# A change to a kernel

A Trainium2 kernel in raw Bass. Each change is traced through the code before it is run; then its result is given, and at the end why.

## The inputs

From the reference program:

~~~python
kernel_name = 'mk_seq_postln_d1_jaxref_r8_549e9b'
_drawn_inputs = setup_inputs
def setup_inputs(seed: int=0):
    np.random.seed(seed)
    _w = jnp.asarray
    def _L0_attn_setup():
        import jax, jax.numpy as jnp
        import numpy as np
        HEAD_NUM = 16
        NEG_BIG = 1000000.0
        key = jax.random.key(seed)
        ks = jax.random.split(key, 5)
        E = 128
        B, S = (1, 512)
        x = jax.random.normal(ks[0], (B, S, E), dtype=jnp.float32)
        W1 = jax.random.normal(ks[1], (E, 3 * E), dtype=jnp.float32) * (1.0 / np.sqrt(E))
        b1 = jax.random.normal(ks[2], (3 * E,), dtype=jnp.float32) * 0.02
        Wp = jax.random.normal(ks[3], (E, E), dtype=jnp.float32) * (1.0 / np.sqrt(E))
        bp = jax.random.normal(ks[4], (E,), dtype=jnp.float32) * 0.02
        return {'x': x, 'W1': W1, 'b1': b1, 'Wp': Wp, 'bp': bp}
    _L0_attn_in = _L0_attn_setup()
    def _L0_ffn_setup():
        import jax, jax.numpy as jnp
        import numpy as np
        DIM = 128
        def _reference_tuple_inner(x, W_r, W_k, W_v, mu_r, mu_k):
            B, T, C = x.shape
            x_prev = jnp.concatenate([jnp.zeros((B, 1, C), x.dtype), x[:, :-1, :]], axis=1)
            xr = mu_r * x + (1.0 - mu_r) * x_prev
            xk = mu_k * x + (1.0 - mu_k) * x_prev
            r = jax.nn.sigmoid(jnp.einsum('btc,dc->btd', xr, W_r))
            k = jnp.einsum('btc,dc->btd', xk, W_k)
            k_act = jnp.square(jax.nn.relu(k))
            out = r * jnp.einsum('btc,dc->btd', k_act, W_v)
            new_state = x[:, -1, :]
            return (out, new_state)
        key = jax.random.key(seed)
        ks = jax.random.split(key, 6)
        B, T, C = (8, 256, DIM)
        x = jax.random.normal(ks[0], (B, T, C), dtype=jnp.float32)
        s = 1.0 / np.sqrt(C)
        W_r = jax.random.uniform(ks[1], (C, C), jnp.float32, -s, s)
        W_k = jax.random.uniform(ks[2], (C, C), jnp.float32, -s, s)
        W_v = jax.random.uniform(ks[3], (C, C), jnp.float32, -s, s)
        mu_r = jax.random.uniform(ks[4], (C,), jnp.float32)
        mu_k = jax.random.uniform(ks[5], (C,), jnp.float32)
        return {'x': x, 'W_r': W_r, 'W_k': W_k, 'W_v': W_v, 'mu_r': mu_r, 'mu_k': mu_k}
    _L0_ffn_in = _L0_ffn_setup()
    _d = {'L0_attn_x': _L0_attn_in['x'], 'L0_attn_W1': _L0_attn_in['W1'], 'L0_attn_b1': _L0_attn_in['b1'], 'L0_attn_Wp': _L0_attn_in['Wp'], 'L0_attn_bp': _L0_attn_in['bp'], 'L0_ffn_W_r': _L0_ffn_in['W_r'], 'L0_ffn_W_k': _L0_ffn_in['W_k'], 'L0_ffn_W_v': _L0_ffn_in['W_v'], 'L0_ffn_mu_r': _L0_ffn_in['mu_r'], 'L0_ffn_mu_k': _L0_ffn_in['mu_k']}
    _x0 = _d['L0_attn_x']
    _d['L0_attn_x'] = jax.random.normal(jax.random.fold_in(jax.random.key(seed), 1), (16, 512, 128), dtype=_x0.dtype)
    del _x0
    return _d
def setup_inputs(seed=0):
    import zlib
    import numpy as np
    out = dict(_drawn_inputs(seed))
    spreads = {}
    factors = {'L0_attn_b1': 3.065, 'L0_attn_bp': 2.784, 'L0_ffn_W_r': 3.182, 'L0_ffn_mu_r': 6.298}
    for name, (base, spread) in spreads.items():
        noise = np.random.default_rng([zlib.crc32(name.encode()), seed]).standard_normal(out[name].shape)
        drawn = base * np.exp(spread * noise) if base else spread * noise
        out[name] = jnp.asarray(drawn.astype(out[name].dtype))
    for name, factor in factors.items():
        out[name] = (out[name] * factor).astype(out[name].dtype)
    return out
~~~

## The kernel

This version passes the check below. Parts that the changes do not touch are left out, as marked.

~~~python
from contextlib import ExitStack
import concourse.bass as bass
from concourse import mybir
F32 = mybir.dt.float32
BF16 = mybir.dt.bfloat16
ACT = mybir.ActivationFunctionType
ALU = mybir.AluOpType
AX_X = mybir.AxisListType.X
P = 128
BATCH, SEQ, E = 16, 512, 128
HEADS, DH = 16, 8
PAIRS = HEADS // 2
BLK = 64
NBLK = SEQ // BLK
TT = SEQ // P
CHUNKS = NBLK // 2 + 1
GROUPS = 2 * CHUNKS
QUARTET = 4
TERMS = 6 * DH
MROWS = 2
LEADING = 3 * DH
PARTS = 3
EPS = 1e-5
MASKED = -1e30
SCALE = DH ** -0.5
C_IDENT, C_DUP, C_MASK, C_END = 0, 128, 256, 320
OFFSET = {"X": 3, "A": 2, "S": 1, "T": 0, "D": -1, "E": -2}
FIRST_STEP, LOOP_FROM, LOOP_TO, LAST_STEP = -3, 2, 12, 17
SPARE_USES = {
    (0, 0): ("A", "xT"), (0, 1): ("A", "q"),
    (1, 0): ("T", "max1"), (1, 1): ("A", "k"),
    (2, 0): ("E", "hT"), (2, 1): ("D", "sums0"),
# ... lines 33 to 38 left out
def is_static(b):
    return isinstance(b, int)
def active(stage, b):
    return not is_static(b) or 0 <= b + OFFSET[stage] < BATCH
def before(stage, b):
    n = b + OFFSET[stage]
    return min(max(n, 0), BATCH) if is_static(b) else n
def spare_before(b, name=None):
    n = 0
    for stage in ("A", "S", "T", "D", "E"):
        uses = sum(s == stage for s, _ in SPARE_USES.values())
        n = n + uses * before(stage, b)
    for _, (stage, use) in sorted(SPARE_USES.items()):
        if use == name:
            break
        if name is not None and active(stage, b):
            n = n + 1
    return n
def last_use(b, name):
    stage = next(s for s, use in SPARE_USES.values() if use == name)
    return spare_before(b - 1, name) + (1 if active(stage, b - 1) else 0)
def max_chunk(c):
    if c == 0 or c == CHUNKS - 1:
        return [(NBLK - 1 - c, 0, BLK * (NBLK - c))]
    return [(NBLK - 1 - c, 0, BLK * (NBLK - c)), (c - 1, BLK * (NBLK - c), BLK * c)]
def exp_chunk(c):
    if c == 0 or c == CHUNKS - 1:
        return [(c, 0, SEQ - BLK * c)]
    return [(c, 0, SEQ - BLK * c), (NBLK - c, SEQ - BLK * c, BLK * c)]
def block_program(nc, x, W1, b1, Wp, bp, Wr, Wk, Wv, mu_r, mu_k, consts, out):
    with ExitStack() as ctx:
        def sb(name, shape, dt=F32):
            return ctx.enter_context(nc.sbuf_tensor(name, shape, dt))
        def ps(name, shape):
            return ctx.enter_context(nc.psum_tensor(name, shape, F32))
        def sem(name):
            return ctx.enter_context(nc.semaphore(name))
        cst = sb("cst", [P, C_END])
        ident = cst[:, C_IDENT:C_IDENT + P]
        dup = sb("dup", [BLK, P], BF16)
        qmask = sb("qmask", [BLK, BLK], BF16)
        w1 = sb("w1", [E, 3 * E])
        w1p = sb("w1p", [E, 3, E])
        wff = sb("wff", [E, 3, E])
        wffT = sb("wffT", [E, 3, E])
        wp = sb("wp", [E, E])
        rows = sb("rows", [1, 4 * E])
        rowsp = sb("rowsp", [1, 3, E])
# ... lines 87 to 92 left out
        xT = sb("xT", [P, 2, SEQ])
        qk_rest = sb("qk_rest", [P, 2, SEQ])
        qk_parts = sb("qk_parts", [P, 2 * PARTS, SEQ], BF16)
        qop = sb("qop", [P, 2, PAIRS, SEQ], BF16)
        kop = sb("kop", [P, 2, PAIRS, SEQ], BF16)
        vop = sb("vop", [P, 2, NBLK, 4, DH, PAIRS])
        rowmax = sb("rowmax", [P, 2, PAIRS, NBLK])
        negmax = sb("negmax", [QUARTET * NBLK, P])
        negmax_parts = sb("negmax_parts", [QUARTET * NBLK, MROWS, P], BF16)
        probs = sb("probs", [P, 2, QUARTET, SEQ])
        osum = sb("osum", [P, 2, SEQ])
        inv = sb("inv", [P, 2, TT, QUARTET, 2])
        attn = sb("attn", [P, TT, HEADS, DH])
        attnT = sb("attnT", [E, SEQ])
        xres = sb("xres", [P, TT, E])
# ... lines 108 to 125 left out
        tps = ps("tps", [P, 2, SEQ])
        sps = ps("sps", [P, 2, 2, SEQ])
        ops = ps("ops", [P, SEQ])
        spare = ps("spare", [P, SEQ])
        d_parts = nc.dram_tensor("d_parts", (2, 2, 2, PAIRS, DH, PARTS, SEQ), BF16, kind="Internal").ap()
        d_max = nc.dram_tensor("d_max", (2, MROWS, 2, QUARTET * NBLK, BLK), BF16, kind="Internal").ap()
        weights_in = sem("weights_in")
        kop_cleared = sem("kop_cleared")
        vop_cleared = sem("vop_cleared")
# ... lines 135 to 148 left out
        s_reduced = sem("s_reduced")
        max_copied = sem("max_copied")
        max_high = sem("max_high")
        max_split = sem("max_split")
        max_out = sem("max_out")
        max_in = [sem("max_in0"), sem("max_in1")]
        t_done = sem("t_done")
        exp_done = sem("exp_done")
        masked_first = sem("masked_first")
        masked = sem("masked")
        pv_done = sem("pv_done")
        o_copied = sem("o_copied")
# ... lines 161 to 181 left out
        stored = sem("stored")
        def wait(eng, semaphore, value, alone=True):
            if is_static(value):
                if value > 0:
                    eng.wait_ge(semaphore, value)
            else:
                value = eng.to_reg(value)
                if alone:
                    eng.wait_ge(armed, 1)
                eng.wait_ge(semaphore, value)
        def part(i, t):
            return qk_parts[:, t if i == 0 else 2 * PARTS - 1 - t, :]
        def run_steps(eng, step):
            for b in range(FIRST_STEP, LOOP_FROM):
                step(b, b % 2)
            with eng.Fori(LOOP_FROM, LOOP_TO, 2) as b:
                step(b, LOOP_FROM % 2)
                step(b + 1, (LOOP_FROM + 1) % 2)
            for b in range(LOOP_TO, LAST_STEP + 1):
                step(b, b % 2)
        block = ctx.enter_context(nc.Block())
        @block.sync
        def _(sp):
# ... lines 205 to 213 left out
            ):
                sp.dma_start(dst, src).then_inc(weights_in, 16)
            def load_operands(par, half):
                prs = slice(QUARTET * half, QUARTET * half + QUARTET)
                for hh in range(2):
                    r = BLK * hh
                    for qk_i, operand, order in ((0, qop, (0, 0, 1)), (1, kop, (2, 1, 2))):
                        src = d_parts[par, qk_i, hh, prs]
                        for i, part in enumerate(order):
                            sp.dma_start(operand[r + DH * i:r + DH * i + DH, par, prs, :],
                                         src[:, :, part, :].rearrange("p d n -> d p n")).then_inc(ops_in[half], 16)
                        sp.dma_start(operand[r + LEADING:r + TERMS, par, prs, :],
                                     src.rearrange("p d t n -> (d t) p n")).then_inc(ops_in[half], 16)
            def load_max(par, half, count):
                wait(sp, max_split, count + 1)
                sp.dma_start(d_max[half].rearrange("i h r q -> r i h q"),
                             negmax_parts[:].rearrange("r i (h q) -> r i h q", h=2)).then_inc(max_out, 16)
                wait(sp, max_out, 16 * (count + 1))
                for hh in range(2):
                    r = BLK * hh + TERMS
                    sp.dma_start(qop[r:r + MROWS, par, QUARTET * half:QUARTET * half + QUARTET, :],
                                 d_max[half, :, hh].rearrange("i r q -> i (r q)")).then_inc(max_in[half], 16)
            def step(b, par):
                other = 1 - par
                if active("S", b):
                    wait(sp, parts_out, 16 * before("A", b))
                    wait(sp, t_done, 4 * GROUPS * before("T", b))
                    wait(sp, s_done, 2 * GROUPS * before("S", b))
                    load_operands(other, 1)
                if active("T", b):
                    load_max(par, 1, 2 * before("T", b) + 1)
                if active("X", b):
                    wait(sp, spare_written, spare_before(b, "xT") + 1 if active("A", b) else spare_before(b))
                    wait(sp, xa_in, 16 * before("X", b))
                    sp.dma_start(xa[:, other], x[b + OFFSET["X"]].rearrange("(t p) e -> p t e", p=P)).then_inc(xa_in, 16)
                if active("D", b):
                    wait(sp, xbias_done, before("D", b))
                    sp.dma_start(xres[:], x[b + OFFSET["D"]].rearrange("(t p) e -> p t e", p=P)).then_inc(xres_in, 16)
                if active("A", b):
                    wait(sp, qk_split, 2 * (before("A", b) + 1))
                    wait(sp, ops_in[0], 256 * before("A", b))
                    wait(sp, ops_in[1], 256 * before("S", b))
                    sp.dma_start(d_parts[par].rearrange("k h p d t n -> (h p d) k t n"),
                                 qk_parts[:].rearrange("r (k t) n -> r k t n", k=2)).then_inc(parts_out, 16)
                if active("S", b):
                    load_max(other, 0, 2 * before("S", b))
                if active("A", b):
                    wait(sp, parts_out, 16 * (before("A", b) + 1))
                    if active("T", b):
                        wait(sp, t_done, 4 * GROUPS * before("T", b) + 4 * CHUNKS)
                    if active("S", b):
                        wait(sp, s_done, 2 * GROUPS * before("S", b) + GROUPS)
                    load_operands(par, 0)
                if active("E", b):
                    wait(sp, result_done, before("E", b) + 1)
                    sp.dma_start(out[b + OFFSET["E"]].rearrange("(t p) e -> p t e", p=P), result[:]).then_inc(stored, 16)
            sp.wait_ge(kop_cleared, 1)
            run_steps(sp, step)
            sp.wait_ge(stored, 16 * BATCH)
        @block.tensor
        def _(pe):
# ... lines 275 to 284 left out
            nc.tensor.matmul(spare[:, E:2 * E], ones[:], rows[:, 3 * E:], start=True, stop=False)
            nc.tensor.matmul(spare[:, E:2 * E], vcol[:].to_broadcast([E, P]), wp[:], start=False, stop=True)\
                .then_inc(setup_pe, 1)
            pe.wait_ge(armed, 1)
            def rowmax_transpose(par, half):
                src = rowmax[:, par, QUARTET * half:QUARTET * half + QUARTET, :].rearrange("p a b -> p (a b)")
                return nc.tensor.transpose(spare[0:QUARTET * NBLK, 0:P], src, ident)
            def tokens_by_weights(tokensT, weights):
                for t in range(TT):
                    last = nc.tensor.matmul(spare[:, P * t:P * t + P], tokensT[:, P * t:P * t + P], weights,
                                            start=True, stop=True)
                return last
            def spare_use(b, par, g, place):
# ... lines 298 to 305 left out
                elif use in ("q", "k"):
                    last = nc.tensor.matmul(spare[:], w1p[:, "qk".index(use), :], xT[:, par], start=True, stop=True)
                elif use == "v":
                    for a in range(NBLK):
                        for hh in range(2):
                            last = nc.tensor.matmul(
                                spare[BLK * hh:BLK * hh + BLK, BLK * a:BLK * a + BLK],
                                xT[:, 1 - par, BLK * a:BLK * a + BLK], w1p[:, 2, BLK * hh:BLK * hh + BLK],
                                start=True, stop=True)
                elif use == "max0":
                    wait(pe, s_reduced, 2 * GROUPS * before("S", b) + GROUPS)
                    last = rowmax_transpose(1 - par, 0)
                elif use == "max1":
                    wait(pe, s_reduced, 2 * GROUPS * (before("T", b) + 1))
                    last = rowmax_transpose(par, 1)
                elif use in ("sums0", "sums1"):
# ... lines 322 to 344 left out
            def t_chunk(b, par, g, i):
                n = 4 * GROUPS * before("T", b) + 4 * g + i
                half, c = divmod(g, CHUNKS)
                if c == 0 and i == 0:
                    wait(pe, max_in[half], 32 * (before("T", b) + 1))
                wait(pe, exp_done, n - 1)
                pair = QUARTET * half + i
                for a, off, w in exp_chunk(c):
                    for hh in range(2):
                        r = slice(BLK * hh, BLK * hh + TERMS + MROWS)
                        last = nc.tensor.matmul(tps[BLK * hh:BLK * hh + BLK, i % 2, off:off + w],
                                                kop[r, par, pair, BLK * a:BLK * a + BLK],
                                                qop[r, par, pair, BLK * a:SEQ], start=True, stop=True)
                last.then_inc(t_done, 1)
            def s_chunk(b, par, g, i):
                n = 2 * GROUPS * before("S", b) + 2 * g + i
                half, c = divmod(g, CHUNKS)
                if c == 0 and i == 0:
                    wait(pe, ops_in[half], 256 * (before("S", b) + 1))
                wait(pe, s_reduced, n - 1)
                for k in range(2):
                    pair = QUARTET * half + 2 * i + k
                    blocks = max_chunk(c)
                    for j, (a, off, w) in enumerate(blocks):
                        for hh in range(2):
                            r = slice(BLK * hh, BLK * hh + LEADING)
                            nc.tensor.matmul(sps[BLK * hh:BLK * hh + BLK, i, k, off:off + w],
                                             qop[r, par, pair, BLK * a:BLK * a + BLK],
                                             kop[r, par, pair, 0:w], start=j == 0, stop=False,
                                             skip_group_check=True)
                    for j, (a, off, w) in enumerate(blocks):
                        last = nc.tensor.matmul(sps[:, i, k, off + w - BLK:off + w], dup[:], qmask[:],
                                                start=False, stop=j == len(blocks) - 1, skip_group_check=True)
                last.then_inc(s_done, 1)
            def pv(b, entries, par, g):
                half, c = divmod(g, CHUNKS)
                if c == 0:
                    wait(pe, o_copied, 2 * entries + half)
                    if half == 0:
                        wait(pe, spare_read, last_use(b, "v"))
                wait(pe, masked, GROUPS * entries + g + 1)
                blocks = exp_chunk(c)
                for a, off, w in blocks:
                    for t in range(QUARTET):
                        last = nc.tensor.matmul(ops[32 * t:32 * t + 32, BLK * a:SEQ],
                                                vop[:, par, a, :, :, QUARTET * half + t].rearrange("k s d -> k (s d)"),
                                                probs[:, g % 2, t, off:off + w],
                                                start=c == 0, stop=c == CHUNKS - 1, skip_group_check=True)
                last.then_inc(pv_done, 1)
            def step(b, par):
                for g in range(GROUPS):
                    if active("T", b):
                        t_chunk(b, par, g, 0)
                        t_chunk(b, par, g, 1)
                    spare_use(b, par, g, 0)
                    if active("S", b):
                        s_chunk(b, 1 - par, g, 0)
                    if active("T", b):
                        t_chunk(b, par, g, 2)
                        t_chunk(b, par, g, 3)
                    if active("S", b):
                        s_chunk(b, 1 - par, g, 1)
                    if g == 0 and active("D", b):
                        pv(b, before("D", b), 1 - par, GROUPS - 1)
                    elif g > 0 and active("T", b):
                        pv(b, before("T", b), par, g - 1)
                    spare_use(b, par, g, 1)
            run_steps(pe, step)
        @block.scalar
        def _(act):
            act.wait_ge(setup_pe, 1)
            nc.scalar.copy(wffT[:, 0:2].rearrange("p a b -> p (a b)"), spare[:, 0:2 * E])
            nc.scalar.activation(wffT[:, 2, :], spare[:, 2 * E:3 * E], ACT.Copy, scale=0.5).then_inc(setup_act, 1)
            act.wait_ge(setup_pe, 2)
            nc.scalar.copy(bias[:, 0:2], spare[:, 0:2])
            nc.scalar.copy(vcol[:], spare[:, 2:3]).then_inc(setup_act, 1)
            act.wait_ge(setup_pe, 3)
            nc.scalar.copy(bias[:, E:2 * E], spare[:, E:2 * E]).then_inc(setup_act, 1)
            act.wait_ge(setup_act, 3)
            act.wait_ge(armed, 1)
            def spare_use(b, par, g, place):
# ... lines 426 to 435 left out
                elif use == "v":
                    wait(act, pv_done, GROUPS * before("T", b))
                    for hh in range(2):
                        r = slice(BLK * hh, BLK * hh + BLK)
                        ins = nc.scalar.copy(vop[r, 1 - par, :, hh].rearrange("k a d p -> k a (d p)"),
                                             spare[r].rearrange("k (a r) -> k a r", a=NBLK))
                elif use == "attnT":
                    ins = nc.scalar.copy(attnT[:], spare[:])
                elif use in ("q", "k"):
                    i = "qk".index(use)
                    wait(act, parts_out, 16 * n)
                    nc.scalar.activation(part(i, 0), spare[:], ACT.Identity, bias=bias[:, i:i + 1])\
                        .then_inc(qk_high, 1)
                    return
                elif use in ("max0", "max1"):
                    ins = nc.scalar.activation(negmax[:], spare[0:QUARTET * NBLK, 0:P], ACT.Copy, scale=-1.0)
                elif use == "hT":
                    wait(act, mixed_done, 2 * n)
                    ins = nc.scalar.copy(hT[:, 1:SEQ + 1], spare[:])
                elif use == "key":
                    wait(act, ksq_done, n)
                    ins = nc.scalar.activation(krelu[:], spare[:], ACT.Relu)
                elif use == "gate":
                    ins = nc.scalar.activation(gate[:], spare[:], ACT.Tanh, scale=0.5)
                ins.then_inc(spare_read, 1)
            def exp_chunk_of(b, g, i):
                n = before("T", b)
                half, c = divmod(g, CHUNKS)
                if i == 0:
                    wait(act, pv_done, GROUPS * n + g - 1)
                wait(act, t_done, 4 * GROUPS * n + 4 * g + i + 1)
                w = SEQ if c < CHUNKS - 1 else SEQ // 2
                nc.scalar.activation(probs[:, g % 2, i, 0:w], tps[:, i % 2, 0:w], ACT.Exp, scale=SCALE)\
                    .then_inc(exp_done, 1)
            def copy_o(n, half, taken):
                wait(act, spare_written, taken)
                wait(act, pv_done, GROUPS * n + CHUNKS * (half + 1))
                nc.scalar.copy(osum[:, half, :], ops[:]).then_inc(o_copied, 1)
            def split_middle(b, i):
                n = 2 * before("A", b) + i
                wait(act, spare_read, spare_before(b, "qk"[i]) + 1)
                nc.scalar.copy(part(i, 1), qk_rest[:, i, :]).then_inc(qk_middle, 1)
            def normalise(i, n, src, dst, done_shift, done):
                wait(act, done_shift, n + 1)
                for t in range(TT):
                    last = nc.scalar.activation(dst[:, t, :], src[:, t, :], ACT.Identity,
                                                bias=shift[:, i, t:t + 1], scale=rstd[:, i, t:t + 1])
                last.then_inc(done, 1)
            def scale_steps(n):
                wait(act, step_done, n + 1)
                wait(act, mixed_done, 2 * n)
                for i in range(2):
                    nc.scalar.activation(scaled[:, i, :], step_d[:], ACT.Copy, scale=mus[:, i:i + 1])\
                        .then_inc(scaled_done, 1)
            def step(b, par):
                for g in range(GROUPS):
                    if active("T", b):
                        exp_chunk_of(b, g, 0)
                        exp_chunk_of(b, g, 1)
                    spare_use(b, par, g, 0)
                    if g == 8 and active("E", b):
                        n = before("E", b)
                        wait(act, stored, 16 * n)
                        normalise(1, n, z, result, shift2_done, result_done)
                    if active("T", b):
                        exp_chunk_of(b, g, 2)
                        exp_chunk_of(b, g, 3)
                    if g == 0 and active("D", b):
                        copy_o(before("D", b), 1, last_use(b, "sums1"))
                    if g == CHUNKS and active("T", b):
                        copy_o(before("T", b), 0, last_use(b + 1, "sums0"))
                    spare_use(b, par, g, 1)
                    if g in (1, 2) and active("A", b):
                        split_middle(b, g - 1)
                    if g == 3 and active("E", b):
                        scale_steps(before("E", b))
                    if g == 9 and active("D", b):
                        wait(act, z_done, before("E", b))
                        normalise(0, before("D", b), y, h[:, 1 - par], shift_done, h_done)
            run_steps(act, step)
        @block.vector
        def _(dve):
            nc.vector.memset(ones[:], 1.0)
            nc.vector.memset(kop[:], 1.0).then_inc(kop_cleared, 1)
            nc.vector.memset(hT[:, 0:1], 0.0)
            dve.wait_ge(vop_cleared, 1)
            for par in range(2):
                for hh in range(2):
                    last = nc.vector.memset(vop[BLK * hh:BLK * hh + BLK, par, :, 2 + hh], 1.0)
            last.then_inc(vop_cleared, 1)
            dve.wait_ge(weights_in, 16 * 10)
            nc.vector.tensor_copy(dup[:], cst[0:BLK, C_DUP:C_DUP + P])
            nc.vector.tensor_copy(qmask[:], cst[0:BLK, C_MASK:C_MASK + BLK])
            for i in range(3):
                order = "c (h p d) -> c h p d" if i < 2 else "c (h d p) -> c h p d"
                nc.vector.tensor_copy(
                    w1p[:, i, :].rearrange(order, h=2, d=DH),
                    w1[:].rearrange("c (p h i d) -> c i h p d", h=2, i=3, d=DH)[:, i])
                last = nc.vector.tensor_copy(
                    rowsp[:, i, :].rearrange(order if i < 2 else "c (p h d) -> c h p d", h=2, d=DH),
                    rows[:, 0:3 * E].rearrange("c (p h i d) -> c i h p d", h=2, i=3, d=DH)[:, i])
            last.then_inc(setup_dve, 1)
            dve.wait_ge(setup_dve, 1)
            dve.wait_ge(setup_act, 3)
            nc.vector.memset(half_power[:], -0.5).then_inc(armed, 1)
            def reduce_chunk(b, par, g, i):
                n = 2 * GROUPS * before("S", b) + 2 * g + i
                half, c = divmod(g, CHUNKS)
                wait(dve, s_done, n + 1, alone=False)
                pairs = slice(QUARTET * half + 2 * i, QUARTET * half + 2 * i + 2)
                for a, off, w in max_chunk(c):
                    last = nc.vector.reduce_max(rowmax[:, par, pairs, a], sps[:, i, :, off:off + w], axis=AX_X)
                last.then_inc(s_reduced, 1)
            def layer_norm_moments(src, i, n, ready, value, done_stats, done_moments):
                wait(dve, ready, value)
                for t in range(TT):
                    last = nc.vector.bn_stats(out=stats[:, i, t, :], in_=src[:, t, :])
                last.then_inc(done_stats, 1)
                wait(dve, done_stats, n + 1)
                for t in range(TT):
                    last = nc.vector.bn_aggr(out=moments[:, i, t, :], in_=stats[:, i, t, :])
                last.then_inc(done_moments, 1)
            def spare_use(b, par, g, place):
# ... lines 559 to 569 left out
                elif use in ("sums0", "sums1"):
                    half = int(use[-1])
                    wait(dve, spare_written, written)
                    tiles = spare[:].rearrange("q (t r s h d) -> q s t r h d", t=TT, r=QUARTET, s=2, h=2)
                    nc.vector.reciprocal(inv[:, half], tiles[:, 1, :, :, :, 0]).then_inc(inv_done, 1)
                    wait(dve, inv_done, 2 * n + half + 1)
                    for t in range(TT):
# ... lines 577 to 591 left out
            def shift_by_mean(i, n, done_rstd, done):
                wait(dve, done_rstd, n + 1)
                nc.vector.scalar_tensor_tensor(shift[:, i, :], moments[:, i, :, 0], -1.0, rstd[:, i, :],
                                               ALU.mult, ALU.mult).then_inc(done, 1)
            def step(b, par):
                for g in range(GROUPS):
                    if active("S", b):
                        reduce_chunk(b, 1 - par, g, 0)
                    if g == 7 and active("E", b):
                        layer_norm_moments(z, 1, before("E", b), z_done, before("E", b) + 1, stats2_done, moments2_done)
                    if g == 8 and active("D", b):
                        layer_norm_moments(y, 0, before("D", b), spare_read, spare_before(b, "project") + 1,
                                           stats_done, moments_done)
                    if g == 8 and active("E", b):
                        shift_by_mean(1, before("E", b), rstd2_done, shift2_done)
                    spare_use(b, par, g, 0)
                    if active("S", b):
                        reduce_chunk(b, 1 - par, g, 1)
                    spare_use(b, par, g, 1)
                    if g == 9 and active("D", b):
                        shift_by_mean(0, before("D", b), rstd_done, shift_done)
            run_steps(dve, step)
        @block.gpsimd
        def _(pool):
            nc.gpsimd.memset(vop[:], 0.0).then_inc(vop_cleared, 1)
            pool.wait_ge(armed, 1)
            def mask_group(b, g):
                n = before("T", b)
                wait(pool, exp_done, 4 * GROUPS * n + 4 * g + 4)
                for hh in range(2):
                    if hh == 1:
                        wait(pool, masked_first, GROUPS * n + g + 1)
                    for _, off, _ in exp_chunk(g % CHUNKS):
                        v = probs[0:BLK * (hh + 1), g % 2, :, off:off + BLK]
                        last = nc.gpsimd.affine_select(out=v, in_=v, compare_op=ALU.is_ge, fill=0.0, base=BLK * hh,
                                                       pattern=[[0, QUARTET], [1, BLK]], channel_multiplier=-1)
                    last.then_inc((masked_first, masked)[hh], 1)
            def split_low(b, i):
                wait(pool, qk_middle, 2 * before("A", b) + i + 1)
                nc.gpsimd.tensor_tensor(part(i, 2), qk_rest[:, i, :], part(i, 1), ALU.subtract).then_inc(qk_split, 1)
            def split_max(n, b, use):
                wait(pool, spare_read, spare_before(b, use) + 1)
                wait(pool, max_out, 16 * n)
                nc.gpsimd.tensor_scalar(negmax_parts[:, 0, :], negmax[:], 1.0, 0.0, ALU.mult, ALU.add).then_inc(max_high, 1)
                wait(pool, max_high, n + 1)
                nc.gpsimd.tensor_tensor(negmax_parts[:, 1, :], negmax[:], negmax_parts[:, 0, :], ALU.subtract)\
                    .then_inc(max_split, 1)
            def inverse_deviation(i, n, done_moments, done_eps, done_rstd):
                wait(pool, done_moments, n + 1)
                nc.gpsimd.tensor_scalar(vareps[:, i, :], moments[:, i, :, 1], EPS, None, ALU.add).then_inc(done_eps, 1)
                wait(pool, done_eps, n + 1)
                nc.gpsimd.tensor_tensor(rstd[:, i, :], vareps[:, i, :], half_power[:], ALU.pow).then_inc(done_rstd, 1)
            def mix(b, part_of_it):
                n = before("E", b)
                if part_of_it == "step":
                    wait(pool, spare_read, spare_before(b, "hT") + 1)
                    nc.gpsimd.tensor_tensor(step_d[:], hT[:, 1:SEQ + 1], hT[:, 0:SEQ], ALU.subtract)\
                        .then_inc(step_done, 1)
                    return
                for i in range(2):
                    wait(pool, scaled_done, 2 * n + i + 1)
                    nc.gpsimd.tensor_tensor(mixed[:, i, :], scaled[:, i, :], hT[:, 0:SEQ], ALU.add)\
                        .then_inc(mixed_done, 1)
            def step(b, par):
                for g in range(GROUPS):
                    if active("T", b):
                        mask_group(b, g)
                    if g == 1 and active("T", b):
                        split_max(2 * before("T", b) + 1, b, "max1")
                    if g == 2 and active("E", b):
                        mix(b, "step")
                    if g == 3 and active("E", b):
                        mix(b, "sum")
                    if g == 4 and active("E", b):
                        n = before("E", b)
                        wait(pool, spare_read, spare_before(b, "key") + 1)
                        nc.gpsimd.tensor_tensor(ksq[:], krelu[:], krelu[:], ALU.mult).then_inc(ksq_done, 1)
                    if g in (2, 3) and active("A", b):
                        split_low(b, g - 2)
                    if g == 5 and active("S", b):
                        split_max(2 * before("S", b), b, "max0")
                    if g == 5 and active("D", b):
                        n = before("D", b)
                        wait(pool, xres_in, 16 * (n + 1))
                        wait(pool, h_done, n)
                        nc.gpsimd.tensor_tensor(xbias[:], xres[:],
                                                bias[:, E:2 * E].unsqueeze(1).to_broadcast([P, TT, E]),
                                                ALU.add).then_inc(xbias_done, 1)
                    if g == 6 and active("E", b):
                        n = before("E", b)
                        wait(pool, spare_read, spare_before(b, "value") + 1)
                        wait(pool, result_done, n)
                        nc.gpsimd.tensor_tensor(z[:].rearrange("p t e -> p (t e)"), gated[:],
                                                h[:, par].rearrange("p t e -> p (t e)"), ALU.add).then_inc(z_done, 1)
                    if g == 7 and active("E", b):
                        inverse_deviation(1, before("E", b), moments2_done, vareps2_done, rstd2_done)
                    if g == 8 and active("D", b):
                        inverse_deviation(0, before("D", b), moments_done, vareps_done, rstd_done)
            run_steps(pool, step)
def shape_constants(np):
    c = np.zeros((P, C_END), np.float32)
    c[:, C_IDENT:C_IDENT + P] = np.eye(P)
    c[0:BLK, C_DUP:C_DUP + P] = np.tile(np.eye(BLK), (1, 2))
    c[0:BLK, C_MASK:C_MASK + BLK] = np.triu(np.full((BLK, BLK), MASKED), 1)
    return c
INPUTS = ["L0_attn_x", "L0_attn_W1", "L0_attn_b1", "L0_attn_Wp", "L0_attn_bp",
          "L0_ffn_W_r", "L0_ffn_W_k", "L0_ffn_W_v", "L0_ffn_mu_r", "L0_ffn_mu_k"]
def kernel(**inputs):
# ... lines 700 to 705 left out
    args = [nc.dram_tensor(name, a.shape, mybir.dt.from_np(a.dtype), kind="ExternalInput").ap()
            for name, a in arrays.items()]
    args.append(nc.dram_tensor("out", (BATCH, SEQ, E), F32, kind="ExternalOutput").ap())
# ... lines 709 to 711 left out
~~~

## The check

Each version is built for the chip and then run in the instruction-level simulator with its race detector on. The run must end, and the outputs must be finite and agree with the reference within bounds. A version can fail by a data race, a semaphore race, a deadlock, NaN or inf, wrong values, a read of memory that it has not written, or a refusal by the build. The simulator fills memory that was never written with NaN and refuses most reads of bytes that still belong to an earlier tile.

## Change 1, to the kernel above

~~~diff
--- before.py
+++ after.py
@@ -10,20 +10,22 @@
 BATCH, SEQ, E = 16, 512, 128
 HEADS, DH = 16, 8
 PAIRS = HEADS // 2
-BLK = 64
+BLK = 128
+HROWS = 64
 NBLK = SEQ // BLK
 TT = SEQ // P
-CHUNKS = NBLK // 2 + 1
+CHUNKS = 5
 GROUPS = 2 * CHUNKS
 QUARTET = 4
 TERMS = 6 * DH
 MROWS = 2
 LEADING = 3 * DH
+MAXIMA = QUARTET * 2 * NBLK
 PARTS = 3
 EPS = 1e-5
 MASKED = -1e30
 SCALE = DH ** -0.5
-C_IDENT, C_DUP, C_MASK, C_END = 0, 128, 256, 320
+C_IDENT, C_MASK, C_END = 0, 128, 256
 OFFSET = {"X": 3, "A": 2, "S": 1, "T": 0, "D": -1, "E": -2}
 FIRST_STEP, LOOP_FROM, LOOP_TO, LAST_STEP = -3, 2, 12, 17
 SPARE_USES = {
@@ -57,14 +59,18 @@
 def last_use(b, name):
     stage = next(s for s, use in SPARE_USES.values() if use == name)
     return spare_before(b - 1, name) + (1 if active(stage, b - 1) else 0)
-def max_chunk(c):
-    if c == 0 or c == CHUNKS - 1:
-        return [(NBLK - 1 - c, 0, BLK * (NBLK - c))]
-    return [(NBLK - 1 - c, 0, BLK * (NBLK - c)), (c - 1, BLK * (NBLK - c), BLK * c)]
-def exp_chunk(c):
-    if c == 0 or c == CHUNKS - 1:
-        return [(c, 0, SEQ - BLK * c)]
-    return [(c, 0, SEQ - BLK * c), (NBLK - c, SEQ - BLK * c, BLK * c)]
+def chunk(c, i, blocks):
+    full, wide, half, narrow = blocks
+    head = (c // 2 + i) % 2
+    if c == CHUNKS - 1:
+        return [(0, half, 0, SEQ // 2), (1, half, SEQ // 2, SEQ // 2)]
+    if c % 2 == 0:
+        return [(head, full, 0, SEQ)]
+    return [(head, wide, 0, SEQ - BLK), (head, narrow, SEQ - BLK, BLK)]
+def exp_chunk(c, i):
+    return chunk(c, i, (0, 1, 2, 3))
+def max_chunk(c, i):
+    return chunk(c, i, (3, 2, 1, 0))
 def block_program(nc, x, W1, b1, Wp, bp, Wr, Wk, Wv, mu_r, mu_k, consts, out):
     with ExitStack() as ctx:
         def sb(name, shape, dt=F32):
@@ -75,7 +81,7 @@
             return ctx.enter_context(nc.semaphore(name))
         cst = sb("cst", [P, C_END])
         ident = cst[:, C_IDENT:C_IDENT + P]
-        dup = sb("dup", [BLK, P], BF16)
+        ident16 = sb("ident16", [P, P], BF16)
         qmask = sb("qmask", [BLK, BLK], BF16)
         w1 = sb("w1", [E, 3 * E])
         w1p = sb("w1p", [E, 3, E])
@@ -95,10 +101,10 @@
         qk_parts = sb("qk_parts", [P, 2 * PARTS, SEQ], BF16)
         qop = sb("qop", [P, 2, PAIRS, SEQ], BF16)
         kop = sb("kop", [P, 2, PAIRS, SEQ], BF16)
-        vop = sb("vop", [P, 2, NBLK, 4, DH, PAIRS])
-        rowmax = sb("rowmax", [P, 2, PAIRS, NBLK])
-        negmax = sb("negmax", [QUARTET * NBLK, P])
-        negmax_parts = sb("negmax_parts", [QUARTET * NBLK, MROWS, P], BF16)
+        vop = sb("vop", [P, 2, TT, PAIRS, 2, 4 * DH])
+        rowmax = sb("rowmax", [P, 2, PAIRS * 2 * NBLK])
+        negmax = sb("negmax", [MAXIMA, P])
+        negmax_parts = sb("negmax_parts", [MAXIMA, MROWS, P], BF16)
         probs = sb("probs", [P, 2, QUARTET, SEQ])
         osum = sb("osum", [P, 2, SEQ])
         inv = sb("inv", [P, 2, TT, QUARTET, 2])
@@ -128,7 +134,7 @@
         ops = ps("ops", [P, SEQ])
         spare = ps("spare", [P, SEQ])
         d_parts = nc.dram_tensor("d_parts", (2, 2, 2, PAIRS, DH, PARTS, SEQ), BF16, kind="Internal").ap()
-        d_max = nc.dram_tensor("d_max", (2, MROWS, 2, QUARTET * NBLK, BLK), BF16, kind="Internal").ap()
+        d_max = nc.dram_tensor("d_max", (2, MROWS, MAXIMA, BLK), BF16, kind="Internal").ap()
         weights_in = sem("weights_in")
         kop_cleared = sem("kop_cleared")
         vop_cleared = sem("vop_cleared")
@@ -154,7 +160,6 @@
         max_in = [sem("max_in0"), sem("max_in1")]
         t_done = sem("t_done")
         exp_done = sem("exp_done")
-        masked_first = sem("masked_first")
         masked = sem("masked")
         pv_done = sem("pv_done")
         o_copied = sem("o_copied")
@@ -216,7 +221,7 @@
             def load_operands(par, half):
                 prs = slice(QUARTET * half, QUARTET * half + QUARTET)
                 for hh in range(2):
-                    r = BLK * hh
+                    r = HROWS * hh
                     for qk_i, operand, order in ((0, qop, (0, 0, 1)), (1, kop, (2, 1, 2))):
                         src = d_parts[par, qk_i, hh, prs]
                         for i, part in enumerate(order):
@@ -226,13 +231,13 @@
                                      src.rearrange("p d t n -> (d t) p n")).then_inc(ops_in[half], 16)
             def load_max(par, half, count):
                 wait(sp, max_split, count + 1)
-                sp.dma_start(d_max[half].rearrange("i h r q -> r i h q"),
-                             negmax_parts[:].rearrange("r i (h q) -> r i h q", h=2)).then_inc(max_out, 16)
+                sp.dma_start(d_max[half].rearrange("i r q -> r i q"), negmax_parts[:]).then_inc(max_out, 16)
                 wait(sp, max_out, 16 * (count + 1))
                 for hh in range(2):
-                    r = BLK * hh + TERMS
+                    r = HROWS * hh + TERMS
                     sp.dma_start(qop[r:r + MROWS, par, QUARTET * half:QUARTET * half + QUARTET, :],
-                                 d_max[half, :, hh].rearrange("i r q -> i (r q)")).then_inc(max_in[half], 16)
+                                 d_max[half].rearrange("i (p h a) q -> h i p (a q)", h=2, a=NBLK)[hh])\
+                        .then_inc(max_in[half], 16)
             def step(b, par):
                 other = 1 - par
                 if active("S", b):
@@ -287,8 +292,8 @@
                 .then_inc(setup_pe, 1)
             pe.wait_ge(armed, 1)
             def rowmax_transpose(par, half):
-                src = rowmax[:, par, QUARTET * half:QUARTET * half + QUARTET, :].rearrange("p a b -> p (a b)")
-                return nc.tensor.transpose(spare[0:QUARTET * NBLK, 0:P], src, ident)
+                return nc.tensor.transpose(spare[0:MAXIMA, 0:P], rowmax[:, par, MAXIMA * half:MAXIMA * half + MAXIMA],
+                                           ident)
             def tokens_by_weights(tokensT, weights):
                 for t in range(TT):
                     last = nc.tensor.matmul(spare[:, P * t:P * t + P], tokensT[:, P * t:P * t + P], weights,
@@ -306,12 +311,7 @@
                 elif use in ("q", "k"):
                     last = nc.tensor.matmul(spare[:], w1p[:, "qk".index(use), :], xT[:, par], start=True, stop=True)
                 elif use == "v":
-                    for a in range(NBLK):
-                        for hh in range(2):
-                            last = nc.tensor.matmul(
-                                spare[BLK * hh:BLK * hh + BLK, BLK * a:BLK * a + BLK],
-                                xT[:, 1 - par, BLK * a:BLK * a + BLK], w1p[:, 2, BLK * hh:BLK * hh + BLK],
-                                start=True, stop=True)
+                    last = tokens_by_weights(xT[:, 1 - par], w1p[:, 2, :])
                 elif use == "max0":
                     wait(pe, s_reduced, 2 * GROUPS * before("S", b) + GROUPS)
                     last = rowmax_transpose(1 - par, 0)
@@ -349,12 +349,10 @@
                     wait(pe, max_in[half], 32 * (before("T", b) + 1))
                 wait(pe, exp_done, n - 1)
                 pair = QUARTET * half + i
-                for a, off, w in exp_chunk(c):
-                    for hh in range(2):
-                        r = slice(BLK * hh, BLK * hh + TERMS + MROWS)
-                        last = nc.tensor.matmul(tps[BLK * hh:BLK * hh + BLK, i % 2, off:off + w],
-                                                kop[r, par, pair, BLK * a:BLK * a + BLK],
-                                                qop[r, par, pair, BLK * a:SEQ], start=True, stop=True)
+                for hh, a, off, w in exp_chunk(c, i):
+                    r = slice(HROWS * hh, HROWS * hh + TERMS + MROWS)
+                    last = nc.tensor.matmul(tps[:, i % 2, off:off + w], kop[r, par, pair, BLK * a:BLK * a + BLK],
+                                            qop[r, par, pair, BLK * a:SEQ], start=True, stop=True)
                 last.then_inc(t_done, 1)
             def s_chunk(b, par, g, i):
                 n = 2 * GROUPS * before("S", b) + 2 * g + i
@@ -362,19 +360,19 @@
                 if c == 0 and i == 0:
                     wait(pe, ops_in[half], 256 * (before("S", b) + 1))
                 wait(pe, s_reduced, n - 1)
+                banks = [max_chunk(c, k) for k in range(2)]
+                blocks = len(banks[0])
+                for j in range(blocks):
+                    for k in range(2):
+                        hh, a, off, w = banks[k][j]
+                        r = slice(HROWS * hh, HROWS * hh + TERMS)
+                        pair = QUARTET * half + 2 * i + k
+                        nc.tensor.matmul(sps[:, i, k, off:off + w], qop[r, par, pair, BLK * a:BLK * a + BLK],
+                                         kop[r, par, pair, 0:w], start=j == 0, stop=False, skip_group_check=True)
                 for k in range(2):
-                    pair = QUARTET * half + 2 * i + k
-                    blocks = max_chunk(c)
-                    for j, (a, off, w) in enumerate(blocks):
-                        for hh in range(2):
-                            r = slice(BLK * hh, BLK * hh + LEADING)
-                            nc.tensor.matmul(sps[BLK * hh:BLK * hh + BLK, i, k, off:off + w],
-                                             qop[r, par, pair, BLK * a:BLK * a + BLK],
-                                             kop[r, par, pair, 0:w], start=j == 0, stop=False,
-                                             skip_group_check=True)
-                    for j, (a, off, w) in enumerate(blocks):
-                        last = nc.tensor.matmul(sps[:, i, k, off + w - BLK:off + w], dup[:], qmask[:],
-                                                start=False, stop=j == len(blocks) - 1, skip_group_check=True)
+                    for j, (_, _, off, w) in enumerate(banks[k]):
+                        last = nc.tensor.matmul(sps[:, i, k, off + w - BLK:off + w], ident16[:], qmask[:],
+                                                start=False, stop=j == blocks - 1, skip_group_check=True)
                 last.then_inc(s_done, 1)
             def pv(b, entries, par, g):
                 half, c = divmod(g, CHUNKS)
@@ -383,11 +381,12 @@
                     if half == 0:
                         wait(pe, spare_read, last_use(b, "v"))
                 wait(pe, masked, GROUPS * entries + g + 1)
-                blocks = exp_chunk(c)
-                for a, off, w in blocks:
+                banks = [exp_chunk(c, t) for t in range(QUARTET)]
+                for j in range(len(banks[0])):
                     for t in range(QUARTET):
+                        hh, a, off, w = banks[t][j]
                         last = nc.tensor.matmul(ops[32 * t:32 * t + 32, BLK * a:SEQ],
-                                                vop[:, par, a, :, :, QUARTET * half + t].rearrange("k s d -> k (s d)"),
+                                                vop[:, par, a, QUARTET * half + t, hh, :],
                                                 probs[:, g % 2, t, off:off + w],
                                                 start=c == 0, stop=c == CHUNKS - 1, skip_group_check=True)
                 last.then_inc(pv_done, 1)
@@ -436,9 +435,8 @@
                 elif use == "v":
                     wait(act, pv_done, GROUPS * before("T", b))
                     for hh in range(2):
-                        r = slice(BLK * hh, BLK * hh + BLK)
-                        ins = nc.scalar.copy(vop[r, 1 - par, :, hh].rearrange("k a d p -> k a (d p)"),
-                                             spare[r].rearrange("k (a r) -> k a r", a=NBLK))
+                        ins = nc.scalar.copy(vop[:, 1 - par, :, :, hh, DH * hh:DH * hh + DH],
+                                             spare[:].rearrange("k (t p h d) -> k h t p d", t=TT, p=PAIRS, h=2)[:, hh])
                 elif use == "attnT":
                     ins = nc.scalar.copy(attnT[:], spare[:])
                 elif use in ("q", "k"):
@@ -448,7 +446,7 @@
                         .then_inc(qk_high, 1)
                     return
                 elif use in ("max0", "max1"):
-                    ins = nc.scalar.activation(negmax[:], spare[0:QUARTET * NBLK, 0:P], ACT.Copy, scale=-1.0)
+                    ins = nc.scalar.activation(negmax[:], spare[0:MAXIMA, 0:P], ACT.Copy, scale=-1.0)
                 elif use == "hT":
                     wait(act, mixed_done, 2 * n)
                     ins = nc.scalar.copy(hT[:, 1:SEQ + 1], spare[:])
@@ -464,8 +462,7 @@
                 if i == 0:
                     wait(act, pv_done, GROUPS * n + g - 1)
                 wait(act, t_done, 4 * GROUPS * n + 4 * g + i + 1)
-                w = SEQ if c < CHUNKS - 1 else SEQ // 2
-                nc.scalar.activation(probs[:, g % 2, i, 0:w], tps[:, i % 2, 0:w], ACT.Exp, scale=SCALE)\
+                nc.scalar.activation(probs[:, g % 2, i, :], tps[:, i % 2, :], ACT.Exp, scale=SCALE)\
                     .then_inc(exp_done, 1)
             def copy_o(n, half, taken):
                 wait(act, spare_written, taken)
@@ -519,20 +516,20 @@
             nc.vector.memset(kop[:], 1.0).then_inc(kop_cleared, 1)
             nc.vector.memset(hT[:, 0:1], 0.0)
             dve.wait_ge(vop_cleared, 1)
-            for par in range(2):
-                for hh in range(2):
-                    last = nc.vector.memset(vop[BLK * hh:BLK * hh + BLK, par, :, 2 + hh], 1.0)
+            for hh in range(2):
+                last = nc.vector.memset(vop[:].rearrange("k b t p h c -> k (b t p) h c")[
+                    :, :, hh, (2 + hh) * DH:(3 + hh) * DH], 1.0)
             last.then_inc(vop_cleared, 1)
             dve.wait_ge(weights_in, 16 * 10)
-            nc.vector.tensor_copy(dup[:], cst[0:BLK, C_DUP:C_DUP + P])
-            nc.vector.tensor_copy(qmask[:], cst[0:BLK, C_MASK:C_MASK + BLK])
+            nc.vector.tensor_copy(ident16[:], ident)
+            nc.vector.tensor_copy(qmask[:], cst[:, C_MASK:C_MASK + BLK])
             for i in range(3):
-                order = "c (h p d) -> c h p d" if i < 2 else "c (h d p) -> c h p d"
+                order = "c (h p d) -> c h p d" if i < 2 else "c (p h d) -> c h p d"
                 nc.vector.tensor_copy(
                     w1p[:, i, :].rearrange(order, h=2, d=DH),
                     w1[:].rearrange("c (p h i d) -> c i h p d", h=2, i=3, d=DH)[:, i])
                 last = nc.vector.tensor_copy(
-                    rowsp[:, i, :].rearrange(order if i < 2 else "c (p h d) -> c h p d", h=2, d=DH),
+                    rowsp[:, i, :].rearrange(order, h=2, d=DH),
                     rows[:, 0:3 * E].rearrange("c (p h i d) -> c i h p d", h=2, i=3, d=DH)[:, i])
             last.then_inc(setup_dve, 1)
             dve.wait_ge(setup_dve, 1)
@@ -542,9 +539,12 @@
                 n = 2 * GROUPS * before("S", b) + 2 * g + i
                 half, c = divmod(g, CHUNKS)
                 wait(dve, s_done, n + 1, alone=False)
-                pairs = slice(QUARTET * half + 2 * i, QUARTET * half + 2 * i + 2)
-                for a, off, w in max_chunk(c):
-                    last = nc.vector.reduce_max(rowmax[:, par, pairs, a], sps[:, i, :, off:off + w], axis=AX_X)
+                for j in range(len(max_chunk(c, 0))):
+                    first, second = (((QUARTET * half + 2 * i + k) * 2 + max_chunk(c, k)[j][0]) * NBLK
+                                     + max_chunk(c, k)[j][1] for k in range(2))
+                    _, _, off, w = max_chunk(c, 0)[j]
+                    last = nc.vector.reduce_max(rowmax[:, par, first:second + 1:second - first],
+                                                sps[:, i, :, off:off + w], axis=AX_X)
                 last.then_inc(s_reduced, 1)
             def layer_norm_moments(src, i, n, ready, value, done_stats, done_moments):
                 wait(dve, ready, value)
@@ -618,14 +618,11 @@
             def mask_group(b, g):
                 n = before("T", b)
                 wait(pool, exp_done, 4 * GROUPS * n + 4 * g + 4)
-                for hh in range(2):
-                    if hh == 1:
-                        wait(pool, masked_first, GROUPS * n + g + 1)
-                    for _, off, _ in exp_chunk(g % CHUNKS):
-                        v = probs[0:BLK * (hh + 1), g % 2, :, off:off + BLK]
-                        last = nc.gpsimd.affine_select(out=v, in_=v, compare_op=ALU.is_ge, fill=0.0, base=BLK * hh,
-                                                       pattern=[[0, QUARTET], [1, BLK]], channel_multiplier=-1)
-                    last.then_inc((masked_first, masked)[hh], 1)
+                for _, _, off, _ in exp_chunk(g % CHUNKS, 0):
+                    v = probs[:, g % 2, :, off:off + BLK]
+                    last = nc.gpsimd.affine_select(out=v, in_=v, compare_op=ALU.is_ge, fill=0.0, base=0,
+                                                   pattern=[[0, QUARTET], [1, BLK]], channel_multiplier=-1)
+                last.then_inc(masked, 1)
             def split_low(b, i):
                 wait(pool, qk_middle, 2 * before("A", b) + i + 1)
                 nc.gpsimd.tensor_tensor(part(i, 2), qk_rest[:, i, :], part(i, 1), ALU.subtract).then_inc(qk_split, 1)
@@ -691,8 +688,7 @@
 def shape_constants(np):
     c = np.zeros((P, C_END), np.float32)
     c[:, C_IDENT:C_IDENT + P] = np.eye(P)
-    c[0:BLK, C_DUP:C_DUP + P] = np.tile(np.eye(BLK), (1, 2))
-    c[0:BLK, C_MASK:C_MASK + BLK] = np.triu(np.full((BLK, BLK), MASKED), 1)
+    c[:, C_MASK:C_MASK + BLK] = np.triu(np.full((BLK, BLK), MASKED), 1)
     return c
 INPUTS = ["L0_attn_x", "L0_attn_W1", "L0_attn_b1", "L0_attn_Wp", "L0_attn_bp",
           "L0_ffn_W_r", "L0_ffn_W_k", "L0_ffn_W_v", "L0_ffn_mu_r", "L0_ffn_mu_k"]
~~~

### Trace

1. Hunks in order.
- Constants: BLK 64→128, HROWS=64, NBLK 8→4, CHUNKS fixed at 5, MAXIMA=4·2·4=32, C_END 256.
- `chunk` replaces both chunk tables and adds a head to each entry.
- `dup`→`ident16` [128,128]; `qmask` becomes [128,128]; `vop` and `rowmax` are relaid out; `negmax`, `negmax_parts` and `d_max` are sized by MAXIMA.
- `masked_first` is removed.
- Sync: `load_operands` uses HROWS; `load_max` has new patterns.
- PE: transpose, `v`, `t_chunk`, `s_chunk` and `pv`.
- ACT: `vop` copy, `negmax`, exp width.
- DVE: `vop` ones, constants, `w1p` order, `reduce_chunk`.
- Pool: one masking pass. Host: the mask constant.

2. Are the semaphore totals disturbed? The old CHUNKS was 8//2+1=5, and the new one is 5. GROUPS stays 10, so `4 * GROUPS`, `2 * GROUPS` and `4 * CHUNKS` keep their values. `load_operands` still issues 2·2·(3+1)=16 DMAs, 256 counts. `load_max` still issues two loads, 32 counts.

3. Does the chunk table cover every causal block once? Take i=0, exp blocks (0,1,2,3).
- c=0: (0,0,0,512).
- c=1: (0,1,0,384), (0,3,384,128).
- c=2: (1,0,0,512).
- c=3: (1,1,0,384), (1,3,384,128).
- c=4: (0,2,0,256), (1,2,256,256).

Each head gets blocks 0 to 3 once. Odd i swaps the heads in c=0..3. For max the blocks are (3,2,1,0): widths 512, 384, 256 and 128 for a=3, 2, 1, 0, each equal to BLK·(a+1). Coverage holds.

4. `s_chunk`: are the extra rows valid? It now reads `HROWS * hh + TERMS`, rows 0:48 or 64:112. `load_operands` writes r..r+24 through `order` and r+24..r+48 through `operand[r + LEADING:r + TERMS, ...]`, all under `wait(pe, ops_in[half], 256 * ...)`. The maxima go to rows 48:50, outside this read. Overwrites are held by the same `s_done` and `t_done` counts. Closed.

5. PSUM bits in `s_chunk`. For c=1, k=0: j=0 has start=True and writes columns 0:384, clearing the bank; j=1 has start=False at 384:512, where bits are clear, so it overwrites. The masks add at 256:384 and 384:512. The mask output is ident16ᵀ·qmask, so row q gets -1e30 where key > q. `np.triu(...,1)` on 128×128 gives that. For c=4 the masks land at 128:256 and 384:512, the diagonal blocks of a=1. No second start in a bank breaks a sum.

6. `reduce_chunk`, i=0, half=0.
- c=0: first=(0·2+0)·4+3=3, second=(1·2+1)·4+3=15, step 12, two entries.
- c=2: first=7, second=11, step 4.
- c=4, j=0: first=1, second=9, step 8.
- Top end, half=1, i=1, c=0: first=51, second=63, stop 64, inside 64.

The step is always positive. Input `[P,2,w]` reduces to `[P,2]`; off and w agree between k=0 and k=1. All 16 indices of two pairs are written over c=0..4, so the 32-wide transpose slice is complete at the `s_reduced` waits.

7. Maxima path. The transpose puts (p h a) on 32 partitions and the query on 128 columns. `negmax_parts` [32,2,128] matches "r i q" of `d_max[half]`. The load view `"i (p h a) q -> h i p (a q)"` at [hh] is [2,4,512]; a has stride 128 and q stride 1, so the merge is legal. The destination is [2 rows, 4 pairs, 512]. Query a·128+q receives its own maximum. `kop` rows 48:50 hold the memset ones. The `max_out` wait separates the DRAM write from the read.

8. `t_chunk`: output partitions are 128 keys of block a, columns are queries BLK·a:512, of width w. Every case fills 512 columns, so the full-width exp reads only written data, c=4 included. A second start=True clears bits, not data, and nothing accumulates there.

9. Row tiles are the awkward place. At c=4, head 0 uses rows 0:50 and head 1 rows 64:114, consecutively, both into `tps[:, i % 2, ...]`, all four quadrants. Before, the heads wrote different halves of the partitions. The Trainium skill's PSUM page says different row tiles may not write one bank × quadrant at the same time, and that it raises an error on the chip. `s_chunk` at c=4 puts a bank-1 matmul between its two heads; `t_chunk` puts nothing there. The TensorE page says matmuls start and complete in program order, but also that different row groups run concurrently, so order does not remove the overlap. Columns are disjoint and values would be exact under program order. Whether the simulator reports a same-queue overlap is not settled by the code; this stays an open hazard under B.

10. `v` and `vop`. `tokens_by_weights` yields spare[token, 128t + column], with columns ordered (p h d) by the new `order`. The bias row already used (p h d) for i=2, so `vcol` is unchanged. The copy's source [P,4,8,8] matches its destination. The stationary slice of 32 columns holds values at 8hh, ones at 16+8hh, zeros elsewhere. Pool's memset supplies the zeros before DVE waits `vop_cleared`; DVE writes the ones. Partition layout (s h d) in `ops` is the same as before. The copy into 1-par still follows `wait(act, pv_done, GROUPS * before("T", b))`.

11. `pv` accumulation. At c=0 each t writes all 512 columns of its quadrant with start=True, once. Later blocks and both heads accumulate; head 0 weights add zero to head 1 rows. At c=4 stop=True is given twice on 256:512. The Trainium skill's PSUM page says the last flag acts as 0x0, and the calls set `skip_group_check=True`. K is 128, so no row tiles arise.

12. Pool masking without `masked_first`. The old two passes overlapped on partitions 0:64; the new one is a single pass per offset, offsets 0 and 384 or 0 and 256, disjoint. The condition q−k ≥ 0 keeps the causal part of each diagonal block. `masked` rises once per group, matching `GROUPS * entries + g + 1`. Larger unmasked exponents are possible above the diagonal of a 128 block, but scaled scores of normal data stay far below fp32 overflow, and the fill discards them.

13. Constants and space. `ident16` and `qmask` are written by DVE after `weights_in`, before `armed`, which PE awaits. `vop` stays at 4096 words, `rowmax` at 128; `cst` shrinks by 256 B and `qmask` grows by 128 B. Omitted parts of `kernel` and `spare_use` leave nothing that these lines depend on visibly.

14. Weighing. Arithmetic, indices, bits and counts all close. The riskiest new access is the c=4 pair in `t_chunk`: one bank, two row tiles, disjoint columns, issued in order on one queue, with `last.then_inc(t_done, 1)` on the final matmul guarding the reader. It is possible rather than certain as a reported conflict. The forecast is a pass, with a bank conflict as the main alternative.

Verdict before the run: it passes the check (chance of passing: 77 in 100).

### Result

The version failed with a data race.

~~~text
PsumBankConflict: PSUM bank conflict (core 0): PE WRITE(sps) and the earlier PE WRITE(sps) both use PSUM bank 2, partitions 0-31, and nothing orders them: the earlier instruction is PE instruction #73 and engine PE is only synchronized with PE instructions through #60. PSUM collision: two Tensor Engine matmuls from different row tiles (stationary operands at SBUF partitions 0 and 64, tiling mode 64x128) write the same PSUM bank quadrant (partitions 0-127 and 0-127) without ordering. The PE array runs different row tiles of one tiling mode concurrently; on trn2 this is NRT error 1004 (PSUM_COLLISION) at 4 or more fp32 columns per matmul and silently wrong sums at 1-2 columns.
Prior Instruction I-776 :  PE Matmult wait:S[s_reduced]>=7 out=[dt.float32@sps_set:[[2048, 128], [1, 256]]] in=[dt.bfloat16@kop_set:[[8192, 48], [1, 256]], dt.bfloat16@qop_set+128:[[8192, 48], [1, 128]]] start_tensor_calc=True stop_tensor_calc=False tile_size=(64, 128) tile_position=(0, 0) 
Current Instruction I-778 :  PE Matmult out=[dt.float32@sps_set+256:[[2048, 128], [1, 256]]] in=[dt.bfloat16@kop_set+524288:[[8192, 48], [1, 256]], dt.bfloat16@qop_set+524416:[[8192, 48], [1, 128]]] start_tensor_calc=False stop_tensor_calc=False tile_size=(64, 128) tile_position=(64, 0) 
~~~

## Trying a fix

Step 9 found this hazard in `t_chunk`, but set `s_chunk` apart because a bank-1 matmul stands between its heads. The message names the latter. At c=4, I-776 writes `sps` columns 0:256 of bank 2 with operands from partition 0; I-778 writes columns 256:512 with operands from partition 64. The matmul between them uses the other bank and orders nothing: I-776 is #73, while PE is synchronized only through #60. The last-chunk entry `(1, half, SEQ // 2, SEQ // 2)`, now written to all 128 partitions, set this off. A completion wait must separate the two heads. The same slip stands in `t_chunk`, so both functions need it; waiting there keeps the new chunk layout whole.

~~~diff
--- before.py
+++ after.py
@@ -162,4 +162,6 @@
         exp_done = sem("exp_done")
         masked = sem("masked")
+        s_first_head = sem("s_first_head")
+        t_first_head = sem("t_first_head")
         pv_done = sem("pv_done")
         o_copied = sem("o_copied")
@@ -354,4 +356,7 @@
                     last = nc.tensor.matmul(tps[:, i % 2, off:off + w], kop[r, par, pair, BLK * a:BLK * a + BLK],
                                             qop[r, par, pair, BLK * a:SEQ], start=True, stop=True)
+                    if c == CHUNKS - 1 and hh == 0:
+                        last.then_inc(t_first_head, 1)
+                        wait(pe, t_first_head, 2 * QUARTET * before("T", b) + QUARTET * half + i + 1)
                 last.then_inc(t_done, 1)
             def s_chunk(b, par, g, i):
@@ -368,6 +373,10 @@
                         r = slice(HROWS * hh, HROWS * hh + TERMS)
                         pair = QUARTET * half + 2 * i + k
-                        nc.tensor.matmul(sps[:, i, k, off:off + w], qop[r, par, pair, BLK * a:BLK * a + BLK],
-                                         kop[r, par, pair, 0:w], start=j == 0, stop=False, skip_group_check=True)
+                        last = nc.tensor.matmul(sps[:, i, k, off:off + w], qop[r, par, pair, BLK * a:BLK * a + BLK],
+                                                kop[r, par, pair, 0:w], start=j == 0, stop=False,
+                                                skip_group_check=True)
+                    if c == CHUNKS - 1 and j == 0:
+                        last.then_inc(s_first_head, 1)
+                        wait(pe, s_first_head, 4 * before("S", b) + 2 * half + i + 1)
                 for k in range(2):
                     for j, (_, _, off, w) in enumerate(banks[k]):
~~~

PE now waits for head 0 before head 1 writes the same bank. `s_first_head` rises four times per sequence and `t_first_head` eight, matching the waits; later increments follow those waits in PE order. Existing counts stand. New risks are two more semaphores, extra register-valued waits in the loop, and a later fault that the early stop hid. The added ordering is direct, so a pass is likely. Chance of passing: 84 in 100.

The patched version passed the check.

The pass confirms that the waits order both heads' writes in `s_chunk` and `t_chunk`; it does not show that each wait is needed by itself, and the patched version was not run on a chip. The hazard itself is cured, and the new chunk layout stays. What is given up is the overlap of the two row tiles at c=4. In `s_chunk` the single wait covers both banks, since the increment it counts is on the k=1 matmul, which follows the k=0 matmul in PE order.

## Why change 1 failed

The deciding rule is in the message and on the PSUM page of the Trainium skill: two different row tiles of one tiling mode must not write one bank × quadrant unordered. Disjoint columns do not help.

Before the change the heads wrote `sps[BLK * hh:BLK * hh + BLK, ...]` with BLK 64, and so used different quadrants.

A chip could be harmed: where the two writes overlap in time, the page gives error 1004 at four or more fp32 columns, and these matmuls write 256.

The trace in hindsight. Step 9 reached the mechanism and excused it in `s_chunk`, as if a matmul to another bank separated the heads. The printed loop over `j` and `k` held no wait, so the same bank was hit two instructions later.

The step then called the report "not settled by the code", and step 14 called the conflict "possible rather than certain". The page that step 9 cited gives the measured condition, and HROWS, K=48 and the 128 output partitions show row tiles that meet it at c=4.

Step 14 consequently named only the pair in `t_chunk`. That pair, K=50 at rows 0 and 64 into one `tps` bank, is a second instance, which the failing run stopped too early to reach. The patched version puts a wait there too. Step 5 checked the has_written bits at c=4 but not the row tiles. The table in step 3 and the indices in step 6 hold.

To carry over. When a change makes matmuls from different row tiles, here with operands at SBUF partitions 0 and 64, write the same output partitions, list the row tile of every write to each PSUM bank × quadrant between two waits. Disjoint columns, or one matmul to another bank in between, do not separate two row tiles.
